# A change to a kernel

A Trainium2 kernel in raw Bass. Each change is traced through the code before it is run; then its result is given, and at the end why.

## The inputs

From the reference program:

~~~python
kernel_name = 'mk_gnn_resnorm_d1_gnn_r32_1f46d2'
_drawn_inputs = setup_inputs
def setup_inputs(seed: int=0):
    np.random.seed(seed)
    _w = jnp.asarray
    def _rec_inputs():
        import jax
        import jax.numpy as jnp
        _gk = jax.random.key(seed)
        x = -0.0003713 + 1 * jax.random.normal(jax.random.fold_in(_gk, 1), (50000, 128), jnp.float32)
        _s = jax.random.randint(jax.random.fold_in(_gk, 2), (25000,), 0, 50000, jnp.int32)
        _d = jax.random.randint(jax.random.fold_in(_gk, 3), (25000,), 0, 50000, jnp.int32)
        _loop = jnp.arange(50000, dtype=jnp.int32)
        src = jnp.concatenate([_s, _d, _loop])
        dst = jnp.concatenate([_d, _s, _loop])
        _o = jnp.argsort(dst, stable=True)
        src = src[_o]
        dst = dst[_o]
        return (x, src, dst)
    x, src, dst = _rec_inputs()
    def _L0_gnn_setup():
        import jax, jax.numpy as jnp
        import numpy as np
        NUM_NODES = 3125
        NUM_EDGES = 50000
        IN_DIM = 128
        OUT_DIM = 128
        key = jax.random.key(seed)
        k_x, k_e, k_ws, k_bs, k_wn, k_bn = jax.random.split(key, 6)
        bound = 1.0 / np.sqrt(IN_DIM)
        return {'x': jax.random.normal(k_x, (NUM_NODES, IN_DIM), dtype=jnp.float32), 'W_self': jax.random.uniform(k_ws, (OUT_DIM, IN_DIM), jnp.float32, -bound, bound), 'b_self': jax.random.uniform(k_bs, (OUT_DIM,), jnp.float32, -bound, bound), 'W_neigh': jax.random.uniform(k_wn, (OUT_DIM, IN_DIM), jnp.float32, -bound, bound), 'b_neigh': jax.random.uniform(k_bn, (OUT_DIM,), jnp.float32, -bound, bound), 'edge_index': jax.random.randint(k_e, (2, NUM_EDGES), 0, NUM_NODES, dtype=jnp.int64)}
    _L0_gnn_all = _L0_gnn_setup()
    _L0_gnn_in = {k: v for k, v in _L0_gnn_all.items() if k in ('W_self', 'b_self', 'W_neigh', 'b_neigh')}
    del _L0_gnn_all
    return {'x': x, 'src': src, 'dst': dst, 'L0_gnn_W_self': _L0_gnn_in['W_self'], 'L0_gnn_b_self': _L0_gnn_in['b_self'], 'L0_gnn_W_neigh': _L0_gnn_in['W_neigh'], 'L0_gnn_b_neigh': _L0_gnn_in['b_neigh']}
def setup_inputs(seed=0):
    import zlib
    import numpy as np
    out = dict(_drawn_inputs(seed))
    spreads = {}
    factors = {}
    for name, (base, spread) in spreads.items():
        noise = np.random.default_rng([zlib.crc32(name.encode()), seed]).standard_normal(out[name].shape)
        drawn = base * np.exp(spread * noise) if base else spread * noise
        out[name] = jnp.asarray(drawn.astype(out[name].dtype))
    for name, factor in factors.items():
        out[name] = (out[name] * factor).astype(out[name].dtype)
    return out
~~~

## The kernel

This version passes the check below. Parts that the changes do not touch are left out, as marked.

~~~python
import numpy as np
import concourse.bass as bass
from concourse import mybir
from contextlib import ExitStack
FP32 = mybir.dt.float32
BF16 = mybir.dt.bfloat16
INT32 = mybir.dt.int32
ALU = mybir.AluOpType
ACT = mybir.ActivationFunctionType
AXIS_X = mybir.AxisListType.X
P = 128
NODES, DIM, EDGES = 50000, 128, 100000
EPS = 1e-5
EDGE_ROWS = 125
EDGE_COLS = EDGES // EDGE_ROWS
BLOCK = 200
BLOCKS = EDGES // BLOCK
BLOCKS_PER_ROW = EDGE_COLS // BLOCK
TILES = -(-NODES // P)
LAST_ROWS = NODES - (TILES - 1) * P
PACKED = EDGES - NODES
CHUNKS = -(-PACKED // P)
COLUMNS = 4
SPREAD = 99
ENTRIES = SPREAD * COLUMNS
WINDOW = 312
SHIFT_BITS = 8
HIGH_BITS = -(1 << 16)
PAD = 400
NO_NODE = 65535
AT_ONCE = 2
TRIO = 3
TRIOS = -(-TILES // TRIO)
FIRST_TRIOS = SPREAD // TRIO
DEEP = 4
PARTS = 3
BIAS_ROWS = (TRIO + 1) * PARTS
SPAN = 192
LONGEST = WINDOW - P
LAP = 4096
MARGIN = SPAN
LAPS = -(-NODES // LAP)
DRIFT = 640
TIGHT_DRIFT = 384
END_DRIFT = 192
TIGHT_CHUNKS = 42
END_CHUNKS = 9
RING = 96
GATHER_SEMS = 8
SUM_BANKS = 4
LOAD = 8
GEN_EDGES = 125
GEN_STEPS = EDGES // GEN_EDGES
GEN_ROWS = 125
GEN_TILES = NODES // GEN_ROWS
ZERO_ROWS = 28
SUM_ROWS = 14 * P * ZERO_ROWS
def gnn_kernel(nc, x, src, dst, w_self, b_self, w_neigh, b_neigh, out):
    with ExitStack() as ctx:
        def sb(name, shape, dtype=FP32):
            return ctx.enter_context(nc.sbuf_tensor(name, shape, dtype))
        def sem(name):
            return ctx.enter_context(nc.semaphore(name))
        weights = build_constants(nc, sb, sem, w_self, b_self, w_neigh, b_neigh)
        with ExitStack() as fast:
            build_common_case(nc, fast, weights, x, src, dst, out)
        with ExitStack() as general:
            build_general_case(nc, general, weights, x, src, dst, out)
def drift_of(chunk):
    from_end = min(chunk, CHUNKS - chunk)
    return END_DRIFT if from_end <= END_CHUNKS else TIGHT_DRIFT if from_end <= TIGHT_CHUNKS else DRIFT
def chunks_starting_below(node):
    return 1 + max(c for c in range(CHUNKS) if P * c - drift_of(c) < node)
def sums_needed(trio):
    return chunks_starting_below(P * TRIO * (trio + 1))
def sums_ahead(trio):
    return min(CHUNKS, sums_needed(min(trio, TRIOS - 1)) + TRIO)
def lap_joined_after(lap):
    return chunks_starting_below(lap * LAP)
def lap_read_by(lap):
    return min(TRIOS - 1, (lap * LAP + MARGIN - 1) // (P * TRIO))
def lap_reused_from(lap):
    return -(-((lap + 1) * LAP - DRIFT - SPAN + 1) // P)
class Constants:
    pass
def build_constants(nc, sb, sem, w_self, b_self, w_neigh, b_neigh):
    k = Constants()
    k.column = sb("column", [P, P])
    k.partition = sb("partition", [P, 1])
    k.identity = sb("identity", [P, P])
    k.ones = sb("ones", [P, 1])
    k.eps = sb("eps", [P, 1])
    k.ws = sb("ws", [P, DIM])
    k.wn = sb("wn", [P, DIM])
    k.wsum = sb("wsum", [P, DIM])
    k.ws_t = sb("ws_t", [P, DIM])
    k.wn_t = sb("wn_t", [P, DIM])
    k.wsum_t = sb("wsum_t", [P, DIM])
# ... lines 99 to 109 left out
    k.inputs = (w_self, b_self, w_neigh, b_neigh)
    return k
def return_sems(k, sem):
    k.iotas = sem("iotas")
    k.weights_landed = sem("weights_landed")
    k.bn_landed = sem("bn_landed")
    k.consts_made = sem("consts_made")
    k.weights_turned = sem("weights_turned")
    k.weights_copied = sem("weights_copied")
    k.parts_made = sem("parts_made")
    k.parts_landed = sem("parts_landed")
def build_common_case(nc, ctx, k, x, src, dst, out):
    def sb(name, shape, dtype=FP32):
        return ctx.enter_context(nc.sbuf_tensor(name, shape, dtype))
    def sem(name):
        return ctx.enter_context(nc.semaphore(name))
    def scratch(name, shape, dtype):
        return nc.dram_tensor(name, shape, dtype, kind="Internal").ap()
# ... lines 128 to 156 left out
    tile_dst = sb("tile_dst", [SPREAD, COLUMNS, WINDOW + 1], INT32)
    words = [sb(f"words{i}", [SPREAD, AT_ONCE, WINDOW], INT32) for i in range(2)]
    flag = sb("flag", [SPREAD, AT_ONCE, WINDOW])
    moves = sb("moves", [SPREAD, AT_ONCE, WINDOW], INT32)
    first_dst = sb("first_dst", [SPREAD, COLUMNS])
    pair_field = sb("pair_field", [SPREAD, 2, COLUMNS, P], INT32)
    pair_value = sb("pair_value", [SPREAD, 2, COLUMNS, P])
    chunk_src = sb("chunk_src", [P, ENTRIES], INT32)
    chunk_dst = sb("chunk_dst", [P, ENTRIES])
    first_node = sb("first_node", [P, ENTRIES])
    local = sb("local", [P, ENTRIES])
    carry = sb("carry", [P, ENTRIES])
    offset_all = sb("offset_all", [1, ENTRIES], INT32)
    offsets = sb("offsets", [1, ENTRIES + LOAD], INT32)
    raw_at = sb("raw_at", [SPREAD, WINDOW])
    kept_in_tile = sb("kept_in_tile", [SPREAD, COLUMNS])
    degrees = sb("degrees", [SPREAD, COLUMNS, P], BF16)
    expected = sb("expected", [1, CHUNKS])
    gap = sb("gap", [1, CHUNKS])
    faults = sb("faults", [1, 8])
    unused = sb("unused", [1, CHUNKS])
    columns = sb("columns", [P, SPAN])
    ring = sb("ring", [P, RING, DIM])
    x_in = [sb(f"x_in{i}", [P, TRIO, DIM]) for i in range(DEEP)]
    pick = [sb(f"pick{i}", [P, TRIO, SPAN]) for i in range(DEEP)]
    sums_t = sb("sums_t", [P, LAP + MARGIN])
    x_t = [sb(f"x_t{i}", [P, TRIO, P]) for i in range(2)]
    degrees_t = [sb(f"degrees_t{i}", [BIAS_ROWS, P], BF16) for i in range(DEEP)]
    y = [sb(f"y{i}", [P, TRIO, DIM]) for i in range(DEEP)]
    stats = [sb(f"stats{i}", [P, TRIO, 6]) for i in range(DEEP)]
    mean_var = [sb(f"mean_var{i}", [P, TRIO, 2]) for i in range(DEEP)]
    std = [sb(f"std{i}", [P, TRIO]) for i in range(DEEP)]
    rstd = [sb(f"rstd{i}", [P, TRIO]) for i in range(DEEP)]
    minus_mean = [sb(f"minus_mean{i}", [P, TRIO]) for i in range(DEEP)]
    result = [sb(f"result{i}", [P, TRIO, DIM]) for i in range(DEEP)]
    bank = [ctx.enter_context(nc.psum_tensor(f"bank{i}", [P, 512], FP32)) for i in range(8)]
    sum_bank, xt_bank, h_bank, list_bank = bank[0:4], bank[4], bank[5:7], bank[7]
    ends_bank = bank[0:2]
    edges_landed = sem("edges_landed")
    next_landed = sem("next_landed")
    next_set = sem("next_set")
    pads_set = sem("pads_set")
    padded_stored = sem("padded_stored")
    ends_landed = sem("ends_landed")
    ends_known = sem("ends_known")
    ends_spread = sem("ends_spread")
# ... lines 203 to 222 left out
    pick_built = sem("pick_built")
    chunks_summed = sem("chunks_summed")
    sums_placed = sem("sums_placed")
    laps_joined = sem("laps_joined")
    laps_cleared = sem("laps_cleared")
# ... lines 228 to 238 left out
    def tiles_of(tau):
        return (1, LAST_ROWS) if tau == TRIOS - 1 else (TRIO, P)
    def chunks_of(tau):
        return range(tau * TRIO, min(tau * TRIO + TRIO, CHUNKS))
    def rows_of(dram, tau):
        tiles, rows = tiles_of(tau)
        first = tau * TRIO * P
        return dram[first:first + (tiles - 1) * P + rows, :].rearrange("(t p) d -> p t d", t=tiles)
    def gathers_upto(tau):
        return 16 * (TRIO * (tau // GATHER_SEMS) + len(chunks_of(tau)))
    joined_at = {(lap * LAP) // (P * TRIO): lap for lap in range(1, LAPS)}
    cleared_at = {lap_read_by(lap): lap for lap in range(LAPS - 1)}
    with nc.Block() as block_:
        @block_.sync
        def _(sp):
            sp.dma_start(end_dst[:], dst.rearrange("(b e) -> b e", e=BLOCK)[:, BLOCK - 1:BLOCK].rearrange("b o -> o b"),
                         allow_slow_non_contiguous=True).then_inc(ends_landed, 16)
            for padded, edges in ((dst_padded, dst), (src_padded, src)):
                sp.dma_start(padded[0:EDGES, :].rearrange("(p e) o -> p (e o)", p=EDGE_ROWS),
# ... lines 258 to 266 left out
            def load_x(tau):
                if tau >= DEEP:
                    sp.wait_ge(y_done, tau - DEEP + 1)
                sp.dma_start(x_in[tau % DEEP][0:tiles_of(tau)[1], 0:tiles_of(tau)[0], :], rows_of(x, tau)).then_inc(x_landed[tau % DEEP], 16)
            def load_degrees(tau):
                tiles, _ = tiles_of(tau)
                if tau >= DEEP:
                    sp.wait_ge(h_done, tau - DEEP + 1)
                sp.dma_start(degrees_t[tau % DEEP][0:tiles * PARTS, :],
                             degrees_dram[tau * TRIO * PARTS:(tau * TRIO + tiles) * PARTS, :]).then_inc(degrees_landed[tau % DEEP], 16)
            def store_degrees(part, j0, j1):
                sp.wait_ge(degrees_done, part)
                for j in range(j0, j1):
                    sp.dma_start(degrees_dram[j * SPREAD * PARTS:(j + 1) * SPREAD * PARTS, :].rearrange("(p a) n -> p a n", a=PARTS),
                                 degrees[:, j, :].unsqueeze(1).to_broadcast([SPREAD, PARTS, P])).then_inc(degrees_stored, 16)
                sp.wait_ge(degrees_stored, 16 * j1)
            def store(tau):
                tiles, rows = tiles_of(tau)
                sp.wait_ge(result_done, tau + 1)
                sp.dma_start(rows_of(out, tau), result[tau % DEEP][0:rows, 0:tiles, :]).then_inc(stored[tau % DEEP], 16)
# ... lines 287 to 291 left out
            sp.dma_start(edge_dst[0:EDGE_ROWS - 1, EDGE_COLS:EDGE_COLS + 1],
                         dst.rearrange("(p e) -> p e", p=EDGE_ROWS)[1:EDGE_ROWS, 0:1],
                         allow_slow_non_contiguous=True).then_inc(next_landed, 16)
            sp.wait_ge(k.parts_made, 3)
            for q in range(TRIO):
# ... lines 297 to 299 left out
            for tau in range(DEEP):
                load_degrees(tau)
            for tau in range(DEEP, TRIOS + DEEP + 2):
                if tau == FIRST_TRIOS:
                    store_degrees(2, 1, 2)
                if tau == 2 * FIRST_TRIOS:
                    store_degrees(3, 2, COLUMNS)
                if tau < TRIOS:
                    load_x(tau)
                    load_degrees(tau)
                if tau >= DEEP + 2:
                    store(tau - DEEP - 2)
            for i in range(DEEP):
                sp.wait_ge(stored[i], 16 * len(range(i, TRIOS, DEEP)))
        @block_.gpsimd
        def _(pool):
            def iota(out_, pattern, multiplier, base=0):
                return nc.gpsimd.iota(out_, pattern, base=base, channel_multiplier=multiplier, allow_small_or_imprecise_dtypes=True)
            iota(end_at[:], [[BLOCK, BLOCKS]], 0, BLOCK - 1).then_inc(k.iotas, 1)
            iota(limit[:], [[P * SPREAD, COLUMNS]], P).then_inc(k.iotas, 1)
            iota(k.column[:], [[1, P]], 0).then_inc(k.iotas, 1)
            iota(k.partition[:], [[1, 1]], 1).then_inc(k.iotas, 1)
            iota(raw_at[:], [[1, WINDOW]], 0).then_inc(k.iotas, 1)
            iota(columns[:], [[1, SPAN]], 0).then_inc(k.iotas, 1)
            iota(expected[:], [[P, CHUNKS]], 0).then_inc(k.iotas, 1)
            nc.gpsimd.memset(sums_t[:, 0:MARGIN], 0.0).then_inc(sums_cleared, 1)
            nc.gpsimd.memset(sums_t[:, LAP:LAP + MARGIN], 0.0).then_inc(sums_cleared, 1)
            def load_blocks(a, js):
                for j in js:
                    nc.gpsimd.indirect_dma_start(dst_block[:, a, j, :], None, dst.rearrange("(b e) -> b e", e=BLOCK),
                                                 bass.IndirectOffsetOnAxis(ap=block_index[:, a, j:j + 1], axis=0)
                                                 ).then_inc(block_landed[a * COLUMNS + j], 16)
            def load_windows(js):
                for j in js:
                    for mine, padded in ((dst_window, dst_padded), (src_window, src_padded)):
                        nc.gpsimd.indirect_dma_start(mine[:, j, :], None, padded,
                                                     bass.IndirectOffsetOnAxis(ap=place_index[:, 0, j:j + 1], axis=0)
                                                     ).then_inc(window_landed[j], 16)
            def load_tile_windows(js):
                for j in js:
                    nc.gpsimd.indirect_dma_start(tile_dst[:, j, :], None, dst_padded,
                                                 bass.IndirectOffsetOnAxis(ap=place_index[:, 1, j:j + 1], axis=0)
                                                 ).then_inc(tile_window_landed[j], 16)
            pool.wait_ge(blocks_found, 1)
            load_blocks(0, [0])
# ... lines 345 to 355 left out
            def gather(c):
                tau = c // TRIO
                if c % TRIO == 0 and tau >= GATHER_SEMS:
                    pool.wait_ge(gathered[tau % GATHER_SEMS], gathers_upto(tau - GATHER_SEMS))
                if c >= RING:
                    pool.wait_ge(chunks_summed, c - RING + 1)
                nc.gpsimd.indirect_dma_start(ring[:, c % RING, :], None, x,
                                             bass.IndirectOffsetOnAxis(ap=chunk_src[:, c:c + 1], axis=0)
                                             ).then_inc(gathered[tau % GATHER_SEMS], 16)
            pool.wait_ge(chunks_known, 1)
# ... lines 366 to 370 left out
            pool.wait_ge(chunks_known, 5)
            for c in range(2 * SPREAD, CHUNKS):
                gather(c)
        @block_.vector
        def _(dve):
            chain = [0]
            def link(ins):
                chain[0] += 1
                ins.then_inc(dve_order, 1)
                dve.wait_ge(dve_order, chain[0])
# ... lines 381 to 384 left out
            v.memset(ones_row[:], 1.0)
            dve.wait_ge(k.iotas, 4)
            v.tensor_scalar(k.identity[:], k.column[:], k.partition[:, 0:1], None, ALU.is_equal).then_inc(k.consts_made, 1)
            link(v.tensor_scalar(k.is_row0[:], k.partition[:], 0.0, None, ALU.is_equal))
# ... lines 389 to 398 left out
            def find_blocks(a, j0, j1):
                for j in range(j0, j1):
                    ins = v.tensor_scalar(below[j][:], ends_bank[a][0:SPREAD, 0:BLOCKS],
                                          limit[:, j:j + 1], 0.0, (ALU.is_le, ALU.is_lt)[a], ALU.add, accum_out=counts[:, a, j:j + 1])
                link(ins)
                link(v.tensor_scalar(block[:, a, j0:j1], counts[:, a, j0:j1], float(BLOCKS - 1), None, ALU.min))
                v.tensor_copy(block_index[:, a, j0:j1], block[:, a, j0:j1]).then_inc(blocks_found, 1)
            def find_rank_places(j0, j1):
                for j in range(j0, j1):
                    dve.wait_ge(block_landed[j], 16)
                v.tensor_tensor(dst_ahead[:, j0:j1, :], dst_block[:, 0, j0:j1, :],
                                raw_at[:, 0:BLOCK].unsqueeze(1).to_broadcast([SPREAD, j1 - j0, BLOCK]), ALU.subtract)
                link(v.scalar_tensor_tensor(rank_bound[:, j0:j1], block[:, 0, j0:j1], float(BLOCK), limit[:, j0:j1], ALU.mult, ALU.subtract))
                for j in range(j0, j1):
                    ins = v.tensor_scalar(below[j][:, 0:BLOCK], dst_ahead[:, j, :], rank_bound[:, j:j + 1], 0.0,
                                          ALU.is_ge, ALU.add, accum_out=in_block[:, 0, j:j + 1])
                link(ins)
                link(v.scalar_tensor_tensor(place[:, 0, j0:j1], block[:, 0, j0:j1], float(BLOCK), in_block[:, 0, j0:j1], ALU.mult, ALU.add))
                v.tensor_scalar(place_index[:, 0, j0:j1], place[:, 0, j0:j1], -1.0, None, ALU.add).then_inc(places_found, 1)
            def find_tile_places(j0, j1):
                for j in range(j0, j1):
                    dve.wait_ge(block_landed[COLUMNS + j], 16)
                    ins = v.tensor_scalar(below[j][:, 0:BLOCK], dst_block[:, 1, j, :], limit[:, j:j + 1], 0.0,
                                          ALU.is_lt, ALU.add, accum_out=in_block[:, 1, j:j + 1])
                link(ins)
                link(v.scalar_tensor_tensor(place[:, 1, j0:j1], block[:, 1, j0:j1], float(BLOCK), in_block[:, 1, j0:j1], ALU.mult, ALU.add))
                v.tensor_copy(place_index[:, 1, j0:j1], place[:, 1, j0:j1]).then_inc(places_found, 1)
            dve.wait_ge(k.iotas, 7)
            dve.wait_ge(ends_spread, 1)
            find_blocks(0, 0, 1)
# ... lines 429 to 432 left out
            def pack_start(j0, j1):
                js, at = slice(j0, j1), slice(0, j1 - j0)
                for j in range(j0, j1):
                    dve.wait_ge(window_landed[j], 32)
                v.tensor_tensor(flag[:, at, :], dst_window[:, js, 1:WINDOW + 1], dst_window[:, js, 0:WINDOW], ALU.is_equal)
                link(v.tensor_copy(first_dst[:, js], dst_window[:, js, 0]))
                for j in range(j0, j1):
                    ins = v.scalar_tensor_tensor(moves[:, j - j0, :], dst_window[:, j, 0:WINDOW], first_dst[:, j:j + 1], flag[:, j - j0, :],
                                                 ALU.subtract, ALU.mult)
                link(ins)
                link(v.scalar_tensor_tensor(words[1][:, at, :], src_window[:, js, :], 16, moves[:, at, :],
                                            ALU.logical_shift_left, ALU.bitwise_or))
            def shift_select(j0, j1, bit):
                js = slice(0, j1 - j0)
                step = 1 << bit
                old, new = 1 - bit % 2, bit % 2
                put = min(WINDOW, P + (1 << SHIFT_BITS) - 2 * step)
                read = min(WINDOW, put + step)
                link(v.tensor_scalar(moves[:, js, 0:read], words[old][:, js, 0:read], 31 - bit, 31,
                                     ALU.logical_shift_left, ALU.arith_shift_right))
                link(v.scalar_tensor_tensor(words[new][:, js, 0:put], moves[:, js, 0:put], -1, words[old][:, js, 0:put],
                                            ALU.bitwise_xor, ALU.bitwise_and))
            def shift_move(j0, j1, bit):
                js = slice(0, j1 - j0)
                step = 1 << bit
                old, new = 1 - bit % 2, bit % 2
                put = min(WINDOW, P + (1 << SHIFT_BITS) - 2 * step)
                read = min(WINDOW, put + step)
                link(v.copy_predicated(words[new][:, js, 0:read - step], moves[:, js, step:read], words[old][:, js, step:read]))
            def pack_bits(j0, j1, bits):
                for bit in bits:
                    shift_select(j0, j1, bit)
                    shift_move(j0, j1, bit)
            def pack_end(j0, j1):
                js, at = slice(j0, j1), slice(0, j1 - j0)
                final = words[1 - SHIFT_BITS % 2]
                v.tensor_scalar(pair_field[:, 0, js, :], final[:, at, 0:P], 16, None, ALU.logical_shift_right)
                link(v.tensor_scalar(pair_field[:, 1, js, :], final[:, at, 0:P], 0xFFFF, None, ALU.bitwise_and))
                for j in range(j0, j1):
                    v.tensor_scalar(pair_value[:, 1, j, :], pair_field[:, 1, j, :], first_dst[:, j:j + 1], None, ALU.add)
                v.tensor_copy(pair_value[:, 0, js, :], pair_field[:, 0, js, :]).then_inc(fields_done, 1)
            def degrees_start(j0, j1):
                js, at = slice(j0, j1), slice(0, j1 - j0)
                for j in range(j0, j1):
                    dve.wait_ge(tile_window_landed[j], 16)
                v.tensor_tensor(flag[:, at, :], tile_dst[:, js, 1:WINDOW + 1], tile_dst[:, js, 0:WINDOW], ALU.not_equal)
                for j in range(j0, j1):
                    ins = v.scalar_tensor_tensor(moves[:, j - j0, :], tile_dst[:, j, 0:WINDOW], limit[:, j:j + 1], raw_at[:], ALU.subtract, ALU.subtract)
                link(ins)
                link(v.scalar_tensor_tensor(words[1][:, at, :], moves[:, at, :], -1.0, flag[:, at, :], ALU.mult, ALU.mult))
            def degrees_bits(j0, j1, bits):
                pack_bits(j0, j1, bits)
            def degrees_end(j0, j1):
                js = slice(j0, j1)
                at = slice(0, j1 - j0)
                final = words[1 - SHIFT_BITS % 2]
                v.reduce_max(kept_in_tile[:, js], final[:, at, 0:P], AXIS_X)
                v.tensor_copy(degrees[:, js, 0:1], final[:, at, 0:1])
                link(v.tensor_tensor(degrees[:, js, 1:P], final[:, at, 1:P], final[:, at, 0:P - 1], ALU.subtract))
                dve.sem_inc(degrees_done, 1)
            def spread_lists(part, c0, c1):
                r0, r1 = max(c0 - 1, 0), c1 - 1
                dve.wait_ge(firsts_spread, part)
                link(v.tensor_copy(first_node[:, c0:c1], list_bank[:, 0:c1 - c0]))
                v.tensor_copy(offset_all[:, c0:c1], first_node[0:1, c0:c1])
                v.tensor_tensor(carry[:, r0:r1], chunk_dst[:, r0:r1], first_node[:, r0 + 1:r1 + 1], ALU.is_equal)
                link(v.tensor_tensor(local[:, c0:c1], chunk_dst[:, c0:c1], first_node[:, c0:c1], ALU.subtract))
                link(v.scalar_tensor_tensor(local[:, r0:r1], carry[:, r0:r1], float(LAP), local[:, r0:r1], ALU.mult, ALU.add))
                v.tensor_scalar(offsets[:, c0:c1], offset_all[:, c0:c1], LAP - 1, None, ALU.bitwise_and).then_inc(offsets_known, 1)
            dve.wait_ge(k.weights_landed, 64)
            v.tensor_tensor(k.wsum[:], k.ws[:], k.wn[:], ALU.add).then_inc(k.consts_made, 1)
            v.tensor_copy(k.bias_row[:, 0, :], k.bn_row[:])
            link(v.tensor_tensor(k.bias_row[:, 1, :], k.bs_row[:], k.bn_row[:], ALU.add))
            v.tensor_copy(k.bias_part[:, 0, :, :], k.bias_row[:]).then_inc(k.parts_made, 1)
            pack_start(0, 1)
            pack_bits(0, 1, range(0, 3))
            find_tile_places(0, COLUMNS)
            pack_bits(0, 1, range(3, 5))
            find_rank_places(1, COLUMNS)
            pack_bits(0, 1, range(5, SHIFT_BITS))
            pack_end(0, 1)
            def take_lists(part, j0, j1):
                c0, c1 = j0 * SPREAD, j1 * SPREAD
                dve.wait_ge(fields_turned, part)
                v.tensor_scalar(chunk_src[:, c0:c1], list_bank[:, 0:c1 - c0], float(NODES - 1), None, ALU.min).then_inc(chunks_known, 1)
                v.tensor_copy(chunk_dst[:, c0:c1], list_bank[:, c1 - c0:2 * (c1 - c0)]).then_inc(chunks_known, 1)
                dve.wait_ge(chunks_known, 2 * part)
            take_lists(1, 0, 1)
            spread_lists(1, 0, SPREAD)
# ... lines 522 to 527 left out
            def check_edges():
                dve.wait_ge(edges_landed, 32)
                dve.wait_ge(next_landed, 16)
                v.tensor_tensor(flag_a[:], edge_src[:], edge_dst[:, 0:EDGE_COLS], ALU.is_equal)
                link(v.tensor_tensor(flag_b[:], edge_dst[:, 1:EDGE_COLS + 1], edge_dst[:, 0:EDGE_COLS], ALU.not_equal))
                link(v.tensor_tensor(flag_b[:], flag_a[:], flag_b[:], ALU.mult))
                v.reduce_sum(checks[0:EDGE_ROWS, 2:3], flag_b[:], AXIS_X)
                link(v.tensor_tensor(flag_a[:], edge_dst[:, 1:EDGE_COLS + 1], edge_dst[:, 0:EDGE_COLS], ALU.is_lt))
                link(v.reduce_sum(checks[0:EDGE_ROWS, 0:1], flag_a[:], AXIS_X))
            def check():
                def count(column, values, bound, how):
                    link(v.tensor_scalar(unused[:, 0:values.shape[1]], values, float(bound), 0.0, how, ALU.add, accum_out=faults[:, column:column + 1]))
                firsts = first_node[0:1, 0:CHUNKS + 1]
                link(v.tensor_tensor(gap[:], firsts[:, 1:CHUNKS + 1], firsts[:, 0:CHUNKS], ALU.subtract))
                count(0, gap[:], LONGEST, ALU.is_gt)
                count(1, gap[:], 1, ALU.is_lt)
                link(v.tensor_tensor(gap[:], firsts[:, 0:CHUNKS], expected[:], ALU.subtract))
                count(2, gap[:], DRIFT, ALU.is_gt)
                count(3, gap[:], -DRIFT, ALU.is_lt)
                count(4, gap[:, 0:TIGHT_CHUNKS + 1], -TIGHT_DRIFT, ALU.is_lt)
                count(5, gap[:, CHUNKS - TIGHT_CHUNKS:CHUNKS], -TIGHT_DRIFT, ALU.is_lt)
                count(6, gap[:, 0:END_CHUNKS + 1], -END_DRIFT, ALU.is_lt)
                count(7, gap[:, CHUNKS - END_CHUNKS:CHUNKS], -END_DRIFT, ALU.is_lt)
                link(v.tensor_copy(unused[:, 0:8], faults[:]))
                v.reduce_sum(checks[0:1, 1:2], unused[:, 0:8], AXIS_X)
                v.reduce_sum(checks[0:SPREAD, 3:4], kept_in_tile[:], AXIS_X).then_inc(checks_done, 1)
            def conclude():
                dve.wait_ge(checks_summed, 1)
                link(v.tensor_copy(check_sums[:], list_bank[0:1, 0:4]))
                link(v.tensor_scalar(check_sums[:, 2:4], check_sums[:, 2:4], float(PACKED), None, ALU.not_equal))
                link(v.reduce_sum(check_all[:], check_sums[:], AXIS_X))
                link(v.tensor_scalar(k.needs_general[:], check_all[:], 0.0, None, ALU.is_gt))
            def build_picks(tau):
                if tau >= DEEP:
                    dve.wait_ge(chunks_summed, TRIO * (tau - DEEP + 1))
                for c in chunks_of(tau):
                    ins = v.tensor_scalar(pick[tau % DEEP][:, c % TRIO, :], columns[:], local[:, c:c + 1], None, ALU.is_equal)
                ins.then_inc(pick_built, 1)
            def residual(tau):
                b = tau % 2
                tiles, rows = tiles_of(tau)
                dve.wait_ge(h_done, tau + 1)
                if tau >= DEEP:
                    dve.wait_ge(result_done, tau - (DEEP - 1))
                v.scalar_tensor_tensor(y[tau % DEEP][0:rows, 0:tiles, :],
                                       h_bank[b][0:rows, 0:tiles * DIM].rearrange("p (q d) -> p q d", q=tiles), 0.0,
                                       x_in[tau % DEEP][0:rows, 0:tiles, :], ALU.max, ALU.add).then_inc(y_done, 1)
            def join_laps(lap):
                dve.wait_ge(sums_placed, lap_joined_after(lap))
                link(v.tensor_tensor(sums_t[:, 0:MARGIN], sums_t[:, 0:MARGIN], sums_t[:, LAP:LAP + MARGIN], ALU.add))
                v.memset(sums_t[:, LAP:LAP + MARGIN], 0.0).then_inc(laps_joined, 1)
            def clear_lap(lap):
                dve.wait_ge(h_done, lap_read_by(lap) + 1)
                v.memset(sums_t[:, 0:MARGIN], 0.0).then_inc(laps_cleared, 1)
            def statistics(tau):
                b = tau % DEEP
                tiles, rows = tiles_of(tau)
                dve.wait_ge(y_done, tau + 1)
                for q in range(tiles):
                    ins = v.bn_stats(stats[b][0:rows, q, :], y[b][0:rows, q, :])
                ins.then_inc(stats_done, 1)
            def aggregate(tau):
                b = tau % DEEP
                tiles, rows = tiles_of(tau)
                dve.wait_ge(stats_done, tau + 1)
                for q in range(tiles):
                    ins = v.bn_aggr(mean_var[b][0:rows, q, :], stats[b][0:rows, q, :])
                ins.then_inc(mean_var_done, 1)
            def invert(tau):
                b = tau % DEEP
                tiles, rows = tiles_of(tau)
                dve.wait_ge(std_done, tau + 1)
                v.reciprocal(rstd[b][0:rows, 0:tiles], std[b][0:rows, 0:tiles]).then_inc(rstd_done, 1)
            def scale_mean(tau):
                b = tau % DEEP
                tiles, rows = tiles_of(tau)
                dve.wait_ge(rstd_done, tau + 1)
                v.scalar_tensor_tensor(minus_mean[b][0:rows, 0:tiles], mean_var[b][0:rows, 0:tiles, 0], -1.0,
                                       rstd[b][0:rows, 0:tiles], ALU.mult, ALU.mult).then_inc(norm_ready, 1)
            def later_lists(t):
                if t == 0:
# ... lines 609 to 655 left out
            built = 3
            for t in range(TRIOS + 2):
                if 1 <= t <= TRIOS:
                    residual(t - 1)
                if t + 1 in joined_at:
# ... lines 661 to 663 left out
                while built * TRIO < sums_ahead(t + 1):
                    build_picks(built)
                    built += 1
                if 1 <= t <= TRIOS:
                    statistics(t - 1)
                if 2 <= t < TRIOS + 2:
                    invert(t - 2)
                if 1 <= t <= TRIOS:
                    aggregate(t - 1)
                if 2 <= t < TRIOS + 2:
                    scale_mean(t - 2)
                later_lists(t)
            conclude()
        @block_.tensor
        def _(pe):
            mm = nc.tensor.matmul
            for a in range(2):
                pe.wait_ge(ends_known, a + 1)
                mm(ends_bank[a][0:SPREAD, 0:BLOCKS], ones_row[0:1, 0:SPREAD], ends[:, a, :], start=True, stop=True).then_inc(ends_spread, 1)
            pe.wait_ge(k.consts_made, 2)
            for i, w in enumerate((k.ws, k.wn, k.wsum)):
                nc.tensor.transpose(bank[3 + i][:, 0:P], w[:], k.identity[:]).then_inc(k.weights_turned, 1)
            def turn_x(tau):
                tiles, rows = tiles_of(tau)
                pe.wait_ge(x_landed[tau % DEEP], 16 * (tau // DEEP + 1))
                if tau >= 1:
                    pe.wait_ge(xt_copied, tau)
                for q in range(tiles):
                    ins = nc.tensor.transpose(xt_bank[:, q * P:q * P + rows], x_in[tau % DEEP][0:rows, q, :], k.identity[0:rows, 0:rows])
                ins.then_inc(xt_turned, 1)
            def sum_chunk(c):
                tau = c // TRIO
                if c % TRIO == 0:
                    pe.wait_ge(pick_built, tau + 1)
                    pe.wait_ge(gathered[tau % GATHER_SEMS], gathers_upto(tau))
                ins = mm(sum_bank[c % SUM_BANKS][:, 0:SPAN], ring[:, c % RING, :], pick[tau % DEEP][:, c % TRIO, :],
                         start=(c == 0), stop=True, skip_group_check=True)
                if c + 1 < CHUNKS:
                    if c + 1 >= SUM_BANKS:
                        pe.wait_ge(sums_placed, c + 2 - SUM_BANKS)
                    ins = mm(sum_bank[(c + 1) % SUM_BANKS][:, 0:1], ring[:, c % RING, :], carry[:, c:c + 1], start=True, stop=False, skip_group_check=True)
                ins.then_inc(chunks_summed, 1)
            def products(tau):
                b = tau % 2
                tiles, rows = tiles_of(tau)
                pe.wait_ge(degrees_landed[tau % DEEP], 16 * (tau // DEEP + 1))
                pe.wait_ge(xt_copied, tau + 1)
                if tau >= 2:
                    pe.wait_ge(y_done, tau - 1)
                pe.wait_ge(sums_placed, sums_needed(tau))
                if tau in joined_at:
                    pe.wait_ge(laps_joined, joined_at[tau])
                mm(h_bank[b][0:rows, 0:tiles * DIM], degrees_t[tau % DEEP][:, 0:rows], k.bias[:, 0:tiles, :], start=True, stop=False)
                for q in range(tiles):
                    h = h_bank[b][0:rows, q * DIM:q * DIM + DIM]
                    at = (tau * TRIO + q) * P % LAP
                    mm(h, x_t[b][:, q, 0:rows], k.wsum_t[:], start=False, stop=False)
                    ins = mm(h, sums_t[:, at:at + rows], k.wn_t[:], start=False, stop=(q == tiles - 1))
                ins.then_inc(h_done, 1)
            def turn_lists(part, j0, j1):
                pe.wait_ge(fields_done, part)
                for a in range(2):
                    for j in range(j0, j1):
                        at = (a * (j1 - j0) + j - j0) * SPREAD
                        ins = nc.tensor.transpose(list_bank[:, at:at + SPREAD], pair_value[:, a, j, :], k.identity[0:SPREAD, 0:SPREAD])
                ins.then_inc(fields_turned, 1)
            def spread_firsts(part, j0, j1):
                pe.wait_ge(chunks_known, 2 * part)
                mm(list_bank[:, 0:(j1 - j0) * SPREAD], k.row0[:], chunk_dst[:, j0 * SPREAD:j1 * SPREAD],
                   start=True, stop=True).then_inc(firsts_spread, 1)
            def later_lists(t):
                if t == 11:
                    turn_lists(2, 1, 2)
                if t == 13:
                    spread_firsts(2, 1, 2)
                if t == 39:
                    turn_lists(3, 2, COLUMNS)
                if t == 41:
                    spread_firsts(3, 2, COLUMNS)
            turn_lists(1, 0, 1)
            spread_firsts(1, 0, 1)
            pe.wait_ge(k.weights_copied, 3)
            pe.wait_ge(k.parts_landed, 16 * 2 * TRIO)
            turn_x(0)
            summed = 0
            for t in range(TRIOS):
                later_lists(t)
                while summed < sums_ahead(t):
                    sum_chunk(summed)
                    summed += 1
                if t + 1 < TRIOS:
                    turn_x(t + 1)
                products(t)
            pe.wait_ge(checks_done, 1)
            mm(list_bank[0:1, 0:4], k.ones[:, 0:1], checks[:], start=True, stop=True).then_inc(checks_summed, 1)
        @block_.scalar
        def _(act):
            for i, w_t in enumerate((k.ws_t, k.wn_t, k.wsum_t)):
                act.wait_ge(k.weights_turned, i + 1)
                nc.scalar.copy(w_t[:], bank[3 + i][:, 0:P]).then_inc(k.weights_copied, 1)
            held = []
            def load_offsets(c):
                while held:
                    act.free_register(held.pop())
                act.wait_ge(offsets_known, 1 + (c + LOAD > SPREAD) + (c + LOAD > 2 * SPREAD))
                held.extend(act.alloc_register(nc.get_next_instruction_name().replace("I-", "offset")) for _ in range(LOAD))
                act.load(held[:], offsets[:, c:c + LOAD])
            def place_sums(c):
                if c % LOAD == 0:
                    load_offsets(c)
                at = act.snap(held[c % LOAD], min_val=0, max_val=LAP - 1)
                act.wait_ge(chunks_summed, c + 1)
                if c == 0:
                    act.wait_ge(sums_cleared, 2)
                else:
                    act.wait_ge(sums_placed, c)
                for lap in range(1, LAPS):
                    if c == lap_joined_after(lap):
                        act.wait_ge(laps_joined, lap)
                    if c == lap_reused_from(lap - 1):
                        act.wait_ge(laps_cleared, lap)
                free_of = (P * c + DRIFT + SPAN - 1 - LAP) // (P * TRIO)
                if free_of >= 0:
                    act.wait_ge(h_done, free_of + 1)
                nc.scalar.copy(sums_t[:, bass.ds(at, SPAN)], sum_bank[c % SUM_BANKS][:, 0:SPAN]).then_inc(sums_placed, 1)
            def copy_x_t(tau):
                b = tau % 2
                tiles, rows = tiles_of(tau)
                act.wait_ge(xt_turned, tau + 1)
                if tau >= 2:
                    act.wait_ge(h_done, tau - 1)
                nc.scalar.copy(x_t[b][:, 0:tiles, 0:rows],
                               xt_bank[:, 0:tiles * P].rearrange("p (q w) -> p q w", q=tiles)[:, :, 0:rows]
                               ).then_inc(xt_copied, 1)
            def deviation(tau):
                b = tau % DEEP
                tiles, rows = tiles_of(tau)
                act.wait_ge(mean_var_done, tau + 1)
                nc.scalar.activation(std[b][0:rows, 0:tiles], mean_var[b][0:rows, 0:tiles, 1], ACT.Sqrt,
                                     bias=k.eps[0:rows, 0:1], scale=1.0).then_inc(std_done, 1)
            def normalise(tau):
                b = tau % DEEP
                tiles, rows = tiles_of(tau)
                act.wait_ge(norm_ready, tau + 1)
                if tau >= DEEP:
                    act.wait_ge(stored[b], 16 * (tau // DEEP))
                for q in range(tiles):
                    ins = nc.scalar.activation(result[b][0:rows, q, :], y[b][0:rows, q, :], ACT.Identity,
                                               bias=minus_mean[b][0:rows, q:q + 1], scale=rstd[b][0:rows, q:q + 1])
                ins.then_inc(result_done, 1)
            copy_x_t(0)
            placed = 0
            for t in range(TRIOS + 3):
                while placed < sums_ahead(t):
                    place_sums(placed)
                    placed += 1
                if t + 1 < TRIOS:
                    copy_x_t(t + 1)
                if 2 <= t < TRIOS + 2:
                    deviation(t - 2)
                if t >= 3:
                    normalise(t - 3)
def build_general_case(nc, ctx, k, x, src, dst, out):
    ROW = DIM + 4
    def sb(name, shape, dtype=FP32):
        return ctx.enter_context(nc.sbuf_tensor(name, shape, dtype))
    def sem(name):
        return ctx.enter_context(nc.semaphore(name))
    sums_dram = nc.dram_tensor("sums_dram", (SUM_ROWS, ROW), FP32, kind="Internal").ap()
# ... lines 833 to 860 left out
    totals_bank = ctx.enter_context(nc.psum_tensor("totals_bank", [P, 512], FP32))
    turn_bank = ctx.enter_context(nc.psum_tensor("turn_bank", [P, 512], FP32))
    h_bank = ctx.enter_context(nc.psum_tensor("gen_h_bank", [P, 512], FP32))
# ... lines 864 to 885 left out
    EDGE_LINKS = 9
    TILE_LINKS = 5
    def only_if_needed(engine, program):
        needed = engine.value_load(k.needs_general[0:1, 0:1], min_val=0, max_val=1)
        with engine.If(needed > 0):
            program(engine)
            engine.nop()
        with engine.Else():
            engine.nop()
        engine.nop()
    with nc.Block() as block:
# ... lines 897 to 919 left out
        def _(pool):
            def program(pool):
                pool.wait_ge(zeroed, 16 * (SUM_ROWS // (P * ZERO_ROWS)))
                with pool.Fori(0, GEN_STEPS, 1) as s:
                    pool.wait_ge(step_landed, s * 48 + 48)
                    pool.sem_inc(rows_wanted, 1)
                    nc.gpsimd.indirect_dma_start(rows[:, 0:DIM], None, x,
                                                 bass.IndirectOffsetOnAxis(ap=src_own[:, 0:1], axis=0)).then_inc(rows_landed, 16)
                    pool.wait_ge(target_done, s + 1)
                    pool.wait_ge(totals_copied, s + 1)
                    pool.sem_inc(adds_wanted, 1)
                    nc.gpsimd.indirect_dma_start(sums_dram, bass.IndirectOffsetOnAxis(ap=target[:, 0:1], axis=0), totals[:], None,
                                                 compute_op=ALU.add).then_inc(added, 16)
            only_if_needed(pool, program)
        @block.vector
        def _(dve):
            def program(dve):
# ... lines 937 to 945 left out
                    def link(ins):
                        links[0] += 1
                        ins.then_inc(order, 1)
                        dve.wait_ge(order, s * EDGE_LINKS + links[0])
# ... lines 950 to 966 left out
                with dve.Fori(0, GEN_TILES, 1) as n:
                    links = [0]
                    def link(ins):
                        links[0] += 1
                        ins.then_inc(order, 1)
                        dve.wait_ge(order, n * TILE_LINKS + (GEN_STEPS * EDGE_LINKS + links[0]))
# ... lines 973 to 980 left out
                    link(v.reciprocal(rstd[:], std[:]))
                    v.tensor_scalar(result[:], y[:], mean_var[:, 0:1], rstd[:, 0:1], ALU.subtract, ALU.mult).then_inc(result_done, 1)
                    dve.wait_ge(stored, n * 16 + 16)
            only_if_needed(dve, program)
        @block.tensor
        def _(pe):
            def program(pe):
                mm = nc.tensor.matmul
                pe.wait_ge(zeros_set, 2)
                with pe.Fori(0, GEN_STEPS, 1) as s:
                    pe.wait_ge(same_done, s + 1)
                    pe.wait_ge(rows_landed, s * 16 + 16)
                    mm(totals_bank[0:GEN_EDGES, 0:ROW], same[:], rows[:], start=True, stop=True).then_inc(totals_done, 1)
                with pe.Fori(0, GEN_TILES, 1) as n:
                    pe.wait_ge(tile_landed, n * 32 + 32)
                    nc.tensor.transpose(turn_bank[:, 0:GEN_ROWS], x_rows[:], k.identity[0:GEN_ROWS, 0:GEN_ROWS])
                    nc.tensor.transpose(turn_bank[:, GEN_ROWS:2 * GEN_ROWS], sum_rows[:, 0:DIM],
                                        k.identity[0:GEN_ROWS, 0:GEN_ROWS]).then_inc(turned, 1)
                    pe.wait_ge(turned_copied, n + 1)
                    mm(h_bank[0:GEN_ROWS, 0:DIM], x_turned[:, 0, :], k.ws_t[:], start=True, stop=False)
                    mm(h_bank[0:GEN_ROWS, 0:DIM], x_turned[:, 1, :], k.wn_t[:], start=False, stop=True).then_inc(h_done, 1)
            only_if_needed(pe, program)
        @block.scalar
        def _(act):
            def program(act):
                with act.Fori(0, GEN_TILES, 1) as n:
                    act.wait_ge(turned, n + 1)
                    nc.scalar.copy(x_turned[:], turn_bank[:, 0:2 * GEN_ROWS].rearrange("p (a r) -> p a r", a=2)).then_inc(turned_copied, 1)
                    act.wait_ge(var_done, n + 1)
                    nc.scalar.activation(std[:], mean_var[:, 1:2], ACT.Sqrt, bias=k.eps[0:GEN_ROWS, 0:1], scale=1.0).then_inc(std_done, 1)
                    act.wait_ge(result_done, n + 1)
                    act.dma_start(out[bass.ds(n * GEN_ROWS, GEN_ROWS), :], result[:]).then_inc(stored, 16)
                act.wait_ge(stored, GEN_TILES * 16)
            only_if_needed(act, program)
INPUTS = ["x", "src", "dst", "L0_gnn_W_self", "L0_gnn_b_self", "L0_gnn_W_neigh", "L0_gnn_b_neigh"]
def kernel(**inputs):
# ... lines 1017 to 1020 left out
    for name in INPUTS:
        a = np.ascontiguousarray(inputs[name])
        arrays[f"in_{name}"] = a
        args.append(nc.dram_tensor(f"in_{name}", a.shape, mybir.dt.from_np(a.dtype), kind="ExternalInput").ap())
    out = nc.dram_tensor("out", (NODES, DIM), FP32, kind="ExternalOutput").ap()
# ... lines 1026 to 1029 left out
~~~

## The check

Each version is built for the chip and then run in the instruction-level simulator with its race detector on. The run must end, and the outputs must be finite and agree with the reference within bounds. A version can fail by a data race, a semaphore race, a deadlock, NaN or inf, wrong values, a read of memory that it has not written, or a refusal by the build. The simulator fills memory that was never written with NaN and refuses most reads of bytes that still belong to an earlier tile.

## Change 1, to the kernel above

~~~diff
--- before.py
+++ after.py
@@ -36,6 +36,7 @@
 PARTS = 3
 BIAS_ROWS = (TRIO + 1) * PARTS
 SPAN = 192
+PAIR = 2
 LONGEST = WINDOW - P
 LAP = 4096
 MARGIN = SPAN
@@ -71,10 +72,12 @@
     return END_DRIFT if from_end <= END_CHUNKS else TIGHT_DRIFT if from_end <= TIGHT_CHUNKS else DRIFT
 def chunks_starting_below(node):
     return 1 + max(c for c in range(CHUNKS) if P * c - drift_of(c) < node)
+def whole_pairs(chunks):
+    return min(CHUNKS, -(-chunks // PAIR) * PAIR)
 def sums_needed(trio):
     return chunks_starting_below(P * TRIO * (trio + 1))
 def sums_ahead(trio):
-    return min(CHUNKS, sums_needed(min(trio, TRIOS - 1)) + TRIO)
+    return whole_pairs(sums_needed(min(trio, TRIOS - 1)) + TRIO)
 def lap_joined_after(lap):
     return chunks_starting_below(lap * LAP)
 def lap_read_by(lap):
@@ -175,10 +178,10 @@
     gap = sb("gap", [1, CHUNKS])
     faults = sb("faults", [1, 8])
     unused = sb("unused", [1, CHUNKS])
-    columns = sb("columns", [P, SPAN])
+    columns = sb("columns", [P, SPAN + 2])
     ring = sb("ring", [P, RING, DIM])
     x_in = [sb(f"x_in{i}", [P, TRIO, DIM]) for i in range(DEEP)]
-    pick = [sb(f"pick{i}", [P, TRIO, SPAN]) for i in range(DEEP)]
+    pick = [sb(f"pick{i}", [P, TRIO, SPAN + 2]) for i in range(DEEP)]
     sums_t = sb("sums_t", [P, LAP + MARGIN])
     x_t = [sb(f"x_t{i}", [P, TRIO, P]) for i in range(2)]
     degrees_t = [sb(f"degrees_t{i}", [BIAS_ROWS, P], BF16) for i in range(DEEP)]
@@ -320,7 +323,7 @@
             iota(k.column[:], [[1, P]], 0).then_inc(k.iotas, 1)
             iota(k.partition[:], [[1, 1]], 1).then_inc(k.iotas, 1)
             iota(raw_at[:], [[1, WINDOW]], 0).then_inc(k.iotas, 1)
-            iota(columns[:], [[1, SPAN]], 0).then_inc(k.iotas, 1)
+            iota(columns[:], [[1, SPAN + 2]], 0).then_inc(k.iotas, 1)
             iota(expected[:], [[P, CHUNKS]], 0).then_inc(k.iotas, 1)
             nc.gpsimd.memset(sums_t[:, 0:MARGIN], 0.0).then_inc(sums_cleared, 1)
             nc.gpsimd.memset(sums_t[:, LAP:LAP + MARGIN], 0.0).then_inc(sums_cleared, 1)
@@ -497,7 +500,7 @@
                 v.tensor_copy(offset_all[:, c0:c1], first_node[0:1, c0:c1])
                 v.tensor_tensor(carry[:, r0:r1], chunk_dst[:, r0:r1], first_node[:, r0 + 1:r1 + 1], ALU.is_equal)
                 link(v.tensor_tensor(local[:, c0:c1], chunk_dst[:, c0:c1], first_node[:, c0:c1], ALU.subtract))
-                link(v.scalar_tensor_tensor(local[:, r0:r1], carry[:, r0:r1], float(LAP), local[:, r0:r1], ALU.mult, ALU.add))
+                link(v.scalar_tensor_tensor(local[:, r0:r1], carry[:, r0:r1], float(SPAN), local[:, r0:r1], ALU.mult, ALU.max))
                 v.tensor_scalar(offsets[:, c0:c1], offset_all[:, c0:c1], LAP - 1, None, ALU.bitwise_and).then_inc(offsets_known, 1)
             dve.wait_ge(k.weights_landed, 64)
             v.tensor_tensor(k.wsum[:], k.ws[:], k.wn[:], ALU.add).then_inc(k.consts_made, 1)
@@ -696,12 +699,15 @@
                 if c % TRIO == 0:
                     pe.wait_ge(pick_built, tau + 1)
                     pe.wait_ge(gathered[tau % GATHER_SEMS], gathers_upto(tau))
-                ins = mm(sum_bank[c % SUM_BANKS][:, 0:SPAN], ring[:, c % RING, :], pick[tau % DEEP][:, c % TRIO, :],
+                frame = SPAN * (c % PAIR)
+                into = sum_bank[c // PAIR % SUM_BANKS]
+                carried = 1 - c % PAIR
+                ins = mm(into[:, frame:frame + SPAN + carried], ring[:, c % RING, :], pick[tau % DEEP][:, c % TRIO, 0:SPAN + carried],
                          start=(c == 0), stop=True, skip_group_check=True)
-                if c + 1 < CHUNKS:
-                    if c + 1 >= SUM_BANKS:
-                        pe.wait_ge(sums_placed, c + 2 - SUM_BANKS)
-                    ins = mm(sum_bank[(c + 1) % SUM_BANKS][:, 0:1], ring[:, c % RING, :], carry[:, c:c + 1], start=True, stop=False, skip_group_check=True)
+                if c % PAIR == 1:
+                    if c // PAIR + 1 >= SUM_BANKS:
+                        pe.wait_ge(sums_placed, PAIR * (c // PAIR + 2 - SUM_BANKS))
+                    ins = mm(sum_bank[(c // PAIR + 1) % SUM_BANKS][:, 0:1], ring[:, c % RING, :], carry[:, c:c + 1], start=True, stop=False, skip_group_check=True)
                 ins.then_inc(chunks_summed, 1)
             def products(tau):
                 b = tau % 2
@@ -772,7 +778,8 @@
                 if c % LOAD == 0:
                     load_offsets(c)
                 at = act.snap(held[c % LOAD], min_val=0, max_val=LAP - 1)
-                act.wait_ge(chunks_summed, c + 1)
+                if c % PAIR == 0:
+                    act.wait_ge(chunks_summed, min(c + PAIR, CHUNKS))
                 if c == 0:
                     act.wait_ge(sums_cleared, 2)
                 else:
@@ -785,7 +792,8 @@
                 free_of = (P * c + DRIFT + SPAN - 1 - LAP) // (P * TRIO)
                 if free_of >= 0:
                     act.wait_ge(h_done, free_of + 1)
-                nc.scalar.copy(sums_t[:, bass.ds(at, SPAN)], sum_bank[c % SUM_BANKS][:, 0:SPAN]).then_inc(sums_placed, 1)
+                frame = SPAN * (c % PAIR)
+                nc.scalar.copy(sums_t[:, bass.ds(at, SPAN)], sum_bank[c // PAIR % SUM_BANKS][:, frame:frame + SPAN]).then_inc(sums_placed, 1)
             def copy_x_t(tau):
                 b = tau % 2
                 tiles, rows = tiles_of(tau)
~~~

### Trace

1. Hunks in order.
 - `PAIR = 2` is a new constant.
 - `whole_pairs` is new, and `sums_ahead` now rounds its count up to an even number, capped at CHUNKS. It drives the loops of PE, ACT and DVE (`build_picks`).
 - `columns`, `pick` and the iota go from SPAN to SPAN + 2 columns (194).
 - `local` for a carried edge becomes the max of 192 and local, where it was local + 4096.
 - `sum_chunk`: two chunks share a PSUM bank in frames 0:192 and 192:384. The even chunk's matmul writes 193 columns, and the separate carry matmul remains only after odd chunks, with a new `sums_placed` wait.
 - `place_sums`: the `chunks_summed` wait becomes one per pair, and the source is a frame of the pair's bank.

2. Space and operands. `pick` grows by 4*3*2*4 = 96 bytes per partition and `columns` by 8, so a sum is not needed. The largest frame end is column 384, inside the 512 fp32 of one bank. `pick` columns 0:193 lie inside 194, and `build_picks` writes the whole row from `columns[:]`, so column 192 is written before the matmul reads it.

3. Does `local` = 192 mark carried edges and nothing else? For a carried edge local equals the gap to the next first node, and `count(0, gap[:], LONGEST, ALU.is_gt)` sends gaps above 184 to the general case. An uncarried edge has a smaller local, and padding is far above 193. So column 192 holds exactly the carries, and it is column 0 of the odd frame.

4. Do the written bits give the right sums? c=0 has start=True on bank 0: columns 0..192 are overwritten and their bits set. c=1 writes 192:384 without start: column 192 adds and 193..383 overwrite, since their bits were cleared. The carry of c=1 goes with start=True to bank 1 column 0, which clears that bank's bits. c=2 then adds on column 0 and overwrites 1..192. This matches the rule in the Trainium skill's PSUM page that a matmul without `first_mm` adds where the bit is set and overwrites where it is clear. CHUNKS = 391, so c=390 is even, has frame 0 and carries nothing on. The values hold.

5. Is a bank reused too early? c=7 carries into bank 0 and waits for sums_placed >= 2*(3+2-4) = 2, so both chunks of pair 0 have been read. A middle trip, c=101: bank (50+1)%4 = 3, whose earlier pair 47 is chunks 94 and 95; the wait is 2*(50-2) = 96. That closes it. ACT reads an even frame after chunks_summed >= c+2, so the odd matmul has finished. The odd place needs no wait of its own, because ACT already passed that one.

6. Do picks reach far enough for the rounded count? DVE at t builds while `built * TRIO < sums_ahead(t + 1)`, the same function PE uses a trip later. At t=11 the target is sums_ahead(12) = 48 (44+3 rounded up), so trios 14 and 15 are built; trio 15 waits for chunks_summed >= 36, and PE reached 42 at its t=11. No stall here.

7. Does the rounding bring ACT to a lap wait sooner? `if c == lap_joined_after(lap): act.wait_ge(laps_joined, lap)` stands inside `place_sums`, which ACT runs before `deviation(t - 2)` in its trip t. DVE's join is placed under `if t + 1 in joined_at:`; the body is partly left out, but the condition is printed. On the DVE, `invert(t - 2)` of one trip precedes the join of the next.

8. Lap 1: joined_after is 35 (128c - 384 < 4096, so c <= 34). joined_at has trio 4096//384 = 10, so DVE joins at t=9. ACT reaches c=35 once sums_ahead >= 36. sums_ahead(8) = 30+3 = 33, rounded to 34; sums_ahead(9) = 36. ACT stops at t=9, and deviation(6) was done at its t=8, so DVE's trip 8 completes. Its join needs sums_placed 35, and c=34 needs chunk 35 summed, which PE also does at t=9. Lap 1 passes.

9. Lap 2: joined_after is 69 (128c < 8192+640, c <= 68). The trio is 8192//384 = 21, so the join is at t=20. sums_ahead(19): sums_needed is 1+64 = 65 (128c < 7680+640, c < 65 gives c=64), plus 3 is 68, already even. c=69 is not reached at t=19. Lap 2 passes too.

10. Lap 3: joined_after is 101 (128c < 12288+640 = 12928, c < 101). The trio is 12288//384 = 32, so DVE joins at t=31. sums_ahead(30): 128c < 11904+640 = 12544, c < 98, so sums_needed is 98, plus 3 is 101. Before the change ACT's trip 30 ended with c=100. `whole_pairs(101)` is 102, so ACT's trip 30 now includes c=101 and waits there for laps_joined >= 3.

11. Can the join still happen? DVE's trip 30 contains `invert(28)`, which waits `std_done` >= 29. The 29th increment is `deviation(28)`, issued by ACT in trip 30 after its `place_sums` loop. ACT is stopped in that loop at c=101. So ACT waits for a join in DVE trip 31, while DVE waits in trip 30 for ACT. `laps_joined` is incremented in `join_laps` alone among the printed lines, and the printed condition puts lap 3 at t+1 = 32. The Trainium skill's PSUM page gives ScalarE and VectorE strict FIFO queues, so neither `deviation(28)` nor the join can move ahead of the blocked wait. The cycle closes on every schedule.

12. Another place: `free_of` at c = 3t+11 gives (384t - 1857)//384 = t-5, so ACT waits for products(t-5), long done. Nothing there.

13. Weighing. Frames, carries, written bits, bank reuse and picks all hold. The fault is the rounding of `sums_ahead(30)` from 101 to 102, which moves ACT's lap-3 wait one trip earlier than the DVE's `invert(28)` allows. It does not depend on data or timing, and no race is found ahead of it. The forecast is a hang, with ACT at c=101 and DVE at `invert(28)`. The only uncertainty is the body under `t + 1 in joined_at`, which is partly left out.

Verdict before the run: it deadlocks (chance of passing: 5 in 100).

### Result

The version deadlocked.

~~~text
DeadlockException: Deadlock detected!
simulate(): machine quiescent with 17 timeline(s) still parked — deadlock:
  Core 0: ACT waits for DVE, DVE waits for ACT.
  The program has branches, so an instruction said to be still to come may never run.
  Core 0: ACT is stuck at I-10160 (EventSemaphore, just before kernel.py:796): laps_joined (Sem165) is 2 and must be >= 3. DVE I-3538 (Memset, kernel.py:581) would add 1, b
~~~

## Trying a fix

Steps 10 and 11 found it: ACT's I-10160 holds `laps_joined` (Sem165) at 2 against 3, and DVE I-3538, the Memset of `join_laps`, would add 1; the message is cut there. `whole_pairs` must keep pairs without exceeding the old count, so it rounds down.

~~~diff
--- before.py
+++ after.py
@@ -74,5 +74,5 @@
     return 1 + max(c for c in range(CHUNKS) if P * c - drift_of(c) < node)
 def whole_pairs(chunks):
-    return min(CHUNKS, -(-chunks // PAIR) * PAIR)
+    return min(CHUNKS, chunks // PAIR * PAIR)
 def sums_needed(trio):
     return chunks_starting_below(P * TRIO * (trio + 1))
~~~

`sums_ahead(30)` becomes 100, so c=101 falls to trip 31, after `deviation(28)`. No trip exceeds the old count, so no lap wait comes earlier. The new risk is too few chunks: rounding leaves `sums_needed` plus at least 2, and a join needs at most 2 more than its trip's `sums_needed`; laps 1, 2 and 10 give 36, 70 and 326 against 35, 69 and 325. The end still reaches 391. A hidden fault remains possible. Chance of passing: 88 in 100.

The patched version passed the check.

The run confirms that rounding down removes the deadlock, and its outputs agree with the reference in the simulator; it was not run on a chip. The patch cures the fault: no join now depends on work that ACT issues only after its wait for that join. It gives up one chunk of lead where the old count was odd and below 391, while the paired banks, frames and carries stay. No other printed place needs mending.

## Why change 1 failed

The rule is that an engine may not run ahead past a wait whose increment depends on work that it still owes later in its own order. Before the change the unrounded lead of `TRIO` ended ACT's trip 30 exactly one chunk short of the lap 3 wait, with nothing to spare. A chip would hang too: the Trainium skill's page on debugging hangs lists unsatisfiable semaphore waits as a usual cause.

The trace in hindsight. Steps 10 and 11 decided it, and they hold. Recounting gives the same 35, 69 and 101 for the three laps, and the same 42 and 48 in step 6.

The join's body under `if t + 1 in joined_at:` is left out. The message, with lap 3 unjoined and a Memset as the missing increment, supports the reading.

Step 3's claim that padding is "far above 193" is not shown. The fill is in left-out lines, and `count(0, gap[:], LONGEST, ALU.is_gt)` also covers the gap from chunk 390 to chunk 391, which starts at rank 50048 and so holds no packed edge. Padding may therefore lie within 184 and count as carried. That does no harm, since column 192 of chunk 390's bank is not read. The patched version passes with the same frames and carries, which shows that its outputs are right in the simulator, not where the padding lies.

To carry over. When a change raises how far one engine runs ahead, recount at every wait in that stretch whether its new last item crosses a wait whose increment another engine issues only after work that the first engine still owes after that wait.
